# A change to a kernel

A Trainium2 kernel in Tile for eight cores. Each change is traced through the code before it is run; then its result is given, and at the end why.

## The inputs

From the reference program:

~~~python
kernel_name = 'mk_seq_preln_d2_jaxref_r8_7c849b'
~~~

The reference program's inputs, by name, type and shape, before any split over the cores:

~~~text
L0_attn_x: bfloat16 [2, 1024, 512]
L0_attn_Wq: bfloat16 [512, 512]
L0_attn_Wk: bfloat16 [512, 128]
L0_attn_Wv: bfloat16 [512, 128]
L0_attn_Wo: bfloat16 [512, 512]
L0_ffn_kernel: bfloat16 [512, 512]
L0_ffn_bias: bfloat16 [512]
L1_attn_qkv_w: bfloat16 [12288, 512]
L1_attn_out_w: bfloat16 [512, 4096]
L1_attn_gate_w: bfloat16 [4096, 512]
L1_attn_norm_w: bfloat16 [4096]
L1_ffn_W: bfloat16 [512, 512]
L1_ffn_b: bfloat16 [512]
L1_ffn_A: bfloat16 [64, 512]
L1_ffn_B: bfloat16 [512, 64]
L1_ffn_gate_w: bfloat16 [4, 512]
L1_ffn_gate_b: bfloat16 [4]
~~~

## The kernel

This version passes the check below. Parts that the changes do not touch are left out, as marked.

~~~python
import numpy as np
import ml_dtypes
# ... lines 3 to 8 stand in the diff
AX = mybir.AxisListType
G8 = [list(range(8))]
ALLC = ("core_a", "core_b", "hbm")
def input_shard_spec():
    return {
        "L0_attn_Wq": (None, ALLC),
        "L0_attn_Wk": (None, ALLC),
        "L0_attn_Wv": (None, ALLC),
        "L1_attn_qkv_w": (ALLC, None),
        "L1_attn_gate_w": (ALLC, None),
        "L1_attn_out_w": (None, ALLC),
        "L1_attn_norm_w": (ALLC,),
# ... lines 21 to 23 left out
def _tables():
# ... lines 25 to 28 left out
    rope = np.stack(
        [np.concatenate([cos16, sin16], 0), np.concatenate([cos16, cos16], 0), np.concatenate([sin16, sin16], 0)], 1
    )
    rope = np.tile(rope, (4, 1, 1))
# ... lines 33 to 44 left out
    tri = (diff >= 0).astype(np.float64)
    return (
# ... lines 47 to 49 left out
        _bf(np.concatenate([np.eye(128), tri], 1)),
    )
def kernel(tc, ins, outs):
    nc = tc.nc
    out = outs[0]
    rope_np, dec_np, sm_np, id_np = _tables()
    rope_d = nc.inline_tensor(rope_np, name="rope_tab")
    dec_d = nc.inline_tensor(dec_np, name="decay_tab")
    sm_d = nc.inline_tensor(sm_np, name="decay_small")
    id_d = nc.inline_tensor(id_np, name="ident_tri")
    x_d = ins["L0_attn_x"]
    pid = nc.sync.partition_id()
    import contextlib
# ... lines 63 to 69 stand in the diff
        def mm(shape=(128, 512), dt=F32, tag="mm"):
            return ps.tile(list(shape), dt, name=tag, tag=tag, bufs=PSB[tag])
        def r4(shape, name):
            return rp.tile(list(shape), BF, name=name, tag="r4")
        def load(name, shape, src, eng=nc.sync, dt=BF):
            t = cst.tile(shape, dt, name=name)
            eng.dma_start(out=t[:], in_=src)
            return t
        es.enter_context(
            tc.manual_schedule(
                engines={
                    mybir.EngineType.PE,
                    mybir.EngineType.Activation,
                    mybir.EngineType.DVE,
                    mybir.EngineType.Pool,
                    mybir.EngineType.SP,
                }
# ... lines 87 to 128 stand in the diff
        dsm = cst.tile([128, 8], F32, name="dsm")
# ... lines 130 to 138 stand in the diff
        nc.sync.dma_start(out=ag_n[0:64, :], in_=ins["L1_ffn_A"][:, :])
        nc.sync.dma_start(out=ag_n[64:68, :], in_=ins["L1_ffn_gate_w"][:, :])
        lb_n = load("lb_n", [128, 4, 64], ins["L1_ffn_B"].rearrange("(o p) r -> p o r", p=128))
        bias1 = load("bias1", [1, 512], ins["L1_ffn_b"].rearrange("(o n) -> o n", o=1))
        gb = load("gb", [1, 4], ins["L1_ffn_gate_b"].rearrange("(o n) -> o n", o=1))
# ... lines 144 to 222 stand in the diff
                    nc.tensor.matmul(
                        pvv[:, b, :], lhsT=xT[:, k, 128 * b : 128 * b + 128], rhs=wv[:, k, :], start=(k == 0), stop=(k == 3)
                    )
# ... lines 226 to 235 stand in the diff
                    for j in range(4):
                        nc.tensor.matmul(
                            po[:, q, j, :],
                            lhsT=pt[:, j, 128 * q : 128 * q + 128],
                            rhs=VA[bt, hk][:, ck, 0:17],
                            start=(c == 0 and q == 0 and j == 0),
                            stop=(c == nch - 1 and q == 3 and j == 3),
                            skip_group_check=True,
                        )
            prev = None
            for c in range(nch):
                hk, ck = divmod(c, 4)
                off = max(0, 128 * c - 512 * h)
                pt = r4([128, 4, 512], "a_pt")
                for j in range(4):
                    sp = mm(tag="s")
                    nc.tensor.matmul(
                        sp[:, off:512],
                        lhsT=KT[bt, hk][32 * j : 32 * j + 32, 128 * ck : 128 * ck + 128],
                        rhs=qt[32 * j : 32 * j + 32, off:512],
                        start=True,
                        stop=True,
                        tile_position=(32 * j, 0),
                    )
                    nc.scalar.activation(pt[:, j, off:512], sp[:, off:512], ACT.Exp, scale=0.25)
                    if j == 3 and hk == h:
                        nc.gpsimd.tensor_tensor(
                            out=pt[:, :, off : off + 128],
                            in0=pt[:, :, off : off + 128],
                            in1=tri.unsqueeze(1).to_broadcast([128, 4, 128]),
                            op=ALU.mult,
# ... lines 267 to 272 stand in the diff
            yield
            rc = wk2.tile([128, 4, 4], F32, name="a_rc")
            nc.vector.reciprocal(out=rc[:], in_=po[:, :, :, 16])
            ao = wk2.tile([128, 4, 4, 16], BF, name="a_ao", bufs=1)
# ... lines 277 to 282 stand in the diff
                    rec[:],
                    ao[:].rearrange("p b j d -> p b (j d)"),
                    remote_sem=cc.sems[0],
                    rearrange="R (S a) b c -> S (b a) R c",
                )
                cc.wait_inc(cc.sems[0], inc, acquire=[rec[:]])
            REC[bt, h] = rec
            yield
        x2t = {bt: cst.tile([128, 512], F32, name=f"x2_{bt}") for bt in range(2)}
        lb = cst.tile([64, 512], BF, name="lb")
        def norm_bf(src, sl, name, res, eps=1e-5):
            st = wk2.tile([128, 6], F32, name=name + "_st")
            mv = wk2.tile([128, 2], F32, name=name + "_mv")
            nc.vector.bn_stats(out=st[sl, :], in_=src)
            nc.vector.bn_aggr(out=mv[sl, :], in_=st[sl, :])
            r = rstd_of(mv[sl, 1:2], eps, sl, 1)
            yield
            y = wk2.tile([128, 512], BF, name=name + "_y", bufs=1)
            nc.vector.tensor_scalar(
                out=y[sl, :], in0=src, scalar1=mv[sl, 0:1], scalar2=r[sl, 0:1], op0=ALU.subtract, op1=ALU.mult
            )
            res.append(y)
        def stage_b(bt, h):
            rec = REC[bt, h]
            sl = slice(64 * h, 64 * h + 64)
            pt = mm((128, 4, 64), BF)
# ... lines 309 to 320 left out
            def tr(y, name):
                pt = mm((128, 4, 64), BF)
                for k in range(4):
                    nc.tensor.transpose(pt[:, k, :], y[sl, 128 * k : 128 * k + 128], ident[sl, sl])
                yT = wk2.tile([128, 4, 64], BF, name=name, bufs=1)
                nc.vector.tensor_copy(out=yT[:], in_=pt[:])
                return yT
            res = []
# ... lines 329 to 333 left out
            nc.tensor.matmul(p2[sl, :], lhsT=ones[0:1, 0:64], rhs=bias0[0:1, :], start=True, stop=False)
            for k in range(4):
                nc.tensor.matmul(p2[sl, :], lhsT=y1T[:, k, :], rhs=wf[:, k, :], start=False, stop=(k == 3))
            x2 = x2t[bt]
            nc.vector.tensor_tensor(out=x2[sl, :], in0=p2[sl, :], in1=x1[sl, :], op=ALU.add)
            yield from norm_bf(x2[sl, :], sl, "b2", res)
            yield
            hS = tr(res[1], "b_hS")
            hT = r4([128, 8, 4, 4, 16], "b_hR")
            hv = hT[:].rearrange("p r k b a -> p r (k b a)")
            with tc.collective(replica_groups=G8, shared_outs=[hv], sems=1) as cc:
                inc = cc.remote_dma_broadcast_einops(
                    hv, hS[:].rearrange("p k t -> p (k t)"), remote_sem=cc.sems[0], repeat="R p f -> S p R f"
                )
                cc.wait_inc(cc.sems[0], inc, acquire=[hv])
# ... lines 349 to 369 stand in the diff
        def prep_out():
            owT_l = r4([128, 4, 512], "wtmp")
            nws = cst.tile([128, 4], F32, name="nws")
            nc.vector.tensor_scalar(out=nws[:], in0=nw[:], scalar1=0.5, scalar2=None, op0=ALU.mult)
            for j in range(4):
                pt = mm((128, 4, 128), BF)
                for o in range(4):
                    nc.tensor.transpose(pt[:, o, :], ow_n[:, o, 128 * j : 128 * j + 128], ident)
                nc.vector.tensor_scalar(
                    out=owT_l[:, j, :],
                    in0=pt[:].rearrange("p o c -> p (o c)"),
                    scalar1=nws[:, j : j + 1],
                    scalar2=None,
# ... lines 383 to 395 stand in the diff
                for k in range(4):
                    nc.tensor.transpose(pt[:, k, :], w1_n[:, o, 128 * k : 128 * k + 128], ident)
                nc.vector.tensor_copy(out=w1T[:, :, 128 * o : 128 * o + 128], in_=pt[:])
                yield
            pt = mm((128, 4, 68), BF)
            for k in range(4):
                nc.tensor.transpose(pt[:, k, :], ag_n[:, 128 * k : 128 * k + 128], ident[0:68, 0:68])
            nc.vector.tensor_copy(out=agT[:], in_=pt[:])
            yield
            pt = mm((64, 4, 128), BF)
            for o in range(4):
                nc.tensor.transpose(pt[:, o, :], lb_n[:, o, :], ident)
            nc.vector.tensor_copy(out=lb[:], in_=pt[:].rearrange("p o c -> p (o c)"))
            yield
        gbuf = {bt: cst.tile([128, 2, 8, 256], BF, name=f"gbuf{bt}") for bt in range(2)}
        ssr = {bt: cst.tile([128, 8], F32, name=f"ssr{bt}") for bt in range(2)}
        kvst, GS, SSS = {}, {}, {}
        def chunk(n, tanh_silu):
            bt, h, c = n // 8, (n // 4) % 2, n % 4
            hC = HC[bt, h][:, c].rearrange("p k r a -> p k (r a)")
            T = {}
# ... lines 417 to 431 stand in the diff
                if name == "vn":
                    for k in range(4):
                        nc.tensor.matmul(
                            sp[:], lhsT=hC[:, k], rhs=wT[:, k, 2].rearrange("p j d -> p (j d)"), start=(k == 0), stop=(k == 3)
                        )
                else:
                    w = {"qT": wT[:, :, 0], "kT": wT[:, :, 1], "tg": gT[:]}[name]
                    for j in range(4):
                        for k in range(4):
                            nc.tensor.matmul(
                                sp[:, 128 * j : 128 * j + 128], lhsT=w[:, k, j, :], rhs=hC[:, k], start=(k == 0), stop=(k == 3)
                            )
                act(name, sp)
            first = h == 0 and c == 0
            last = h == 1 and c == 3
            def chain():
# ... lines 448 to 462 left out
                if not last:
                    pt = mm((128, 4, 128), BF, tag="ch")
# ... lines 465 to 472 left out
                po = mm((128, 4, 128), tag="ch")
# ... lines 474 to 504 left out
                if c == 3:
                    gb_ = gbuf[bt][:, h]
                    sr = ssr[bt][64 * h : 64 * h + 64, :].unsqueeze(2)
                    with tc.collective(replica_groups=G8, shared_outs=[gb_, sr], sems=1) as cc:
                        i1 = cc.remote_dma_broadcast_einops(
                            sr, sss[:], remote_sem=cc.sems[0], rearrange="R (S a) b c -> S (b a) R c"
                        )
                        i2 = cc.remote_dma_broadcast_einops(
                            gb_,
                            gs[:].rearrange("p s j b a -> p s (j b a)"),
                            remote_sem=cc.sems[0],
                            rearrange="R p S f -> S p R f",
                        )
# ... lines 518 to 600 stand in the diff
            for _ in range(n):
                if next(g, "end") == "end":
                    return False
            return True
# ... lines 605 to 648 stand in the diff
            for i, name in enumerate(("vn", "kT", "qT", "tg")):
                if n < 16:
                    unit(name)
# ... lines 652 to 664 stand in the diff
~~~

## The check

Each version is built for the chip and then run in the instruction-level simulator with its race detector on. The run must end, and the outputs must be finite and agree with the reference within bounds. A version can fail by a data race, a semaphore race, a deadlock, NaN or inf, wrong values, a read of memory that it has not written, or a refusal by the build. The simulator fills memory that was never written with NaN and refuses most reads of bytes that still belong to an earlier tile. Tile gives a tile its slot at its first write; tiles of one tag take their slots in the order in which the code first writes them, while other ready work may be reordered; a deadlock over slots is found when the kernel is built.

## Change 1, to the kernel above

~~~diff
--- before.py
+++ after.py
@@ -3,6 +3,8 @@
 from concourse import mybir
 import concourse.bass as bass
 F32 = mybir.dt.float32
+I32 = mybir.dt.int32
+ET = mybir.EngineType
 BF = mybir.dt.bfloat16
 ACT = mybir.ActivationFunctionType
 ALU = mybir.AluOpType
@@ -63,7 +65,7 @@
     with contextlib.ExitStack() as es:
         cst = es.enter_context(tc.sbuf_pool(name="cst", bufs=1))
         wk2 = es.enter_context(tc.sbuf_pool(name="wk2", bufs=2))
-        rp = es.enter_context(tc.sbuf_pool(name="rp", bufs=14))
+        rp = es.enter_context(tc.sbuf_pool(name="rp", bufs=13))
         wk3 = es.enter_context(tc.sbuf_pool(name="wk3", bufs=4))
         ps = es.enter_context(tc.psum_pool(name="ps", bufs=1))
         PSB = {"s": 2, "acc": 1, "qk": 2, "ch": 2, "mm": 1}
@@ -87,42 +89,49 @@
             )
         )
         xt = {}
-        def load_x(bt, h):
+        def load_x(bt, h, parts=1):
             t = r4([128, 4, 512], "x_in")
-            nc.sync.dma_start(out=t[:], in_=x_d[bt, 512 * h : 512 * h + 512, :].rearrange("(b p) d -> p b d", p=128))
+            w = 4 // parts
+            for i in range(parts):
+                lo = 512 * h + 128 * w * i
+                nc.sync.dma_start(
+                    out=t[:, w * i : w * i + w, :], in_=x_d[bt, lo : lo + 128 * w, :].rearrange("(b p) d -> p b d", p=128)
+                )
             xt[bt, h] = t
-        load_x(0, 0)
-        wq = load("wq", [128, 4, 64], ins["L0_attn_Wq"].rearrange("(k p) n -> p k n", p=128), nc.scalar)
-        wk = load("wk", [128, 4, 16], ins["L0_attn_Wk"].rearrange("(k p) n -> p k n", p=128), nc.scalar)
-        wv = load("wv", [128, 4, 16], ins["L0_attn_Wv"].rearrange("(k p) n -> p k n", p=128), nc.scalar)
-        idt = load("idt", [128, 256], id_d[:, :])
-        ident, tri = idt[:, 0:128], idt[:, 128:256]
-        rope = cst.tile([128, 2, 3, 512], BF, name="rope")
-        nc.sync.dma_start(out=rope[:, 0], in_=rope_d[:, :, 0:512])
-        load_x(0, 1)
-        nc.sync.dma_start(out=rope[:, 1], in_=rope_d[:, :, 512:1024])
-        wo = load("wo", [128, 4, 512], ins["L0_attn_Wo"].rearrange("(k p) n -> p k n", p=128))
-        xres = {bt: cst.tile([128, 512], BF, name=f"xres{bt}") for bt in range(2)}
-        def load_xres(bt):
-            for h in range(2):
-                for b in range(4):
-                    p = 64 * h + 16 * b
-                    v = x_d[bt, 512 * h + 128 * b : 512 * h + 128 * b + 128, :].rearrange("(s a) d -> s a d", s=8)
-                    nc.sync.dma_start(
-                        out=xres[bt][p : p + 16, :], in_=v[bass.ds(pid, 1), :, :].rearrange("s a d -> (s a) d")
-                    )
-        load_xres(0)
-        wf = load("wf", [128, 4, 512], ins["L0_ffn_kernel"].rearrange("(k p) n -> p k n", p=128))
-        bias0 = load("bias0", [1, 512], ins["L0_ffn_bias"].rearrange("(o n) -> o n", o=1))
         wn = []
-        for j in range(4):
+        def load_wn(j):
             t = r4([128, 4, 512], "wtmp")
             nc.sync.dma_start(
                 out=t[:, 0:3, :], in_=ins["L1_attn_qkv_w"][384 * j : 384 * j + 384, :].rearrange("(c p) d -> p c d", p=128)
             )
             nc.sync.dma_start(out=t[:, 3, :], in_=ins["L1_attn_gate_w"][128 * j : 128 * j + 128, :])
             wn.append(t)
+        load_x(0, 0, 4)
+        wq = load("wq", [128, 4, 64], ins["L0_attn_Wq"].rearrange("(k p) n -> p k n", p=128), nc.scalar)
+        wk = load("wk", [128, 4, 16], ins["L0_attn_Wk"].rearrange("(k p) n -> p k n", p=128), nc.scalar)
+        wv = load("wv", [128, 4, 16], ins["L0_attn_Wv"].rearrange("(k p) n -> p k n", p=128), nc.scalar)
+        idt = load("idt", [128, 256], id_d[:, :])
+        ident, tri = idt[:, 0:128], idt[:, 128:256]
+        load_wn(0)
+        rope = cst.tile([128, 2, 3, 512], BF, name="rope")
+        nc.sync.dma_start(out=rope[:, 0], in_=rope_d[:, :, 0:512])
+        load_x(0, 1)
+        nc.sync.dma_start(out=rope[:, 1], in_=rope_d[:, :, 512:1024])
+        load_wn(1)
+        wo = load("wo", [128, 4, 512], ins["L0_attn_Wo"].rearrange("(k p) n -> p k n", p=128))
+        xres = {bt: cst.tile([128, 512], BF, name=f"xres{bt}") for bt in range(2)}
+        def load_xres(bt):
+            v = x_d[bt].rearrange("(hb s a) d -> s hb a d", s=8, a=16)
+            nc.sync.dma_start(out=xres[bt][:], in_=v[bass.ds(pid, 1)].rearrange("s hb a d -> (s hb) a d"))
+        load_xres(0)
         load_x(1, 0)
+        load_wn(2)
+        wf = load("wf", [128, 4, 512], ins["L0_ffn_kernel"].rearrange("(k p) n -> p k n", p=128))
+        bias0 = load("bias0", [1, 512], ins["L0_ffn_bias"].rearrange("(o n) -> o n", o=1))
+        load_wn(3)
+        ow_n = r4([128, 4, 512], "wtmp")
+        nc.sync.dma_start(out=ow_n[:], in_=ins["L1_attn_out_w"].rearrange("(o p) c -> p o c", p=128))
+        nw = load("nw", [128, 4], ins["L1_attn_norm_w"].rearrange("(j p) -> p j", p=128))
         load_x(1, 1)
         dec = cst.tile([128, 2, 4, 128], BF, name="dec")
         nc.sync.dma_start(out=dec[:], in_=dec_d[bass.ds(pid, 1), :, :, :, :].rearrange("c p t j n -> (c p) t j n"))
@@ -130,9 +139,6 @@
         nc.sync.dma_start(out=dsm[:], in_=sm_d[bass.ds(pid, 1), :, :].rearrange("c p j -> (c p) j"))
         dmask, qdec, kdec, bdec = dec[:, 0], dec[:, 1], dsm[:, 0:4], dsm[:, 4:8]
         load_xres(1)
-        ow_n = r4([128, 4, 512], "wtmp")
-        nc.sync.dma_start(out=ow_n[:], in_=ins["L1_attn_out_w"].rearrange("(o p) c -> p o c", p=128))
-        nw = load("nw", [128, 4], ins["L1_attn_norm_w"].rearrange("(j p) -> p j", p=128))
         w1_n = r4([128, 4, 512], "wtmp")
         nc.sync.dma_start(out=w1_n[:], in_=ins["L1_ffn_W"].rearrange("(o p) d -> p o d", p=128))
         ag_n = cst.tile([68, 512], BF, name="ag_n")
@@ -144,79 +150,119 @@
         mhalf = cst.tile([128, 4], F32, name="mhalf")
         nc.gpsimd.memset(mhalf[:], -0.5)
         ones = cst.tile([128, 128], BF, name="ones")
-        nc.gpsimd.memset(ones[:], 1.0)
+        nc.vector.memset(ones[:], 1.0)
+        bones = cst.tile([128, 4], BF, name="bones")
+        nc.vector.memset(bones[:], 0.0)
+        for j in range(4):
+            nc.vector.memset(bones[32 * j : 32 * j + 32, j : j + 1], 1.0)
         VA = {}
         for bt in range(2):
             for h in range(2):
                 VA[bt, h] = cst.tile([128, 4, 32], BF, name=f"va{bt}{h}")
-                nc.gpsimd.memset(VA[bt, h][:], 1.0)
-        wqp = cst.tile([128, 4, 4, 32], BF, name="wqp")
-        wq4 = wq[:].rearrange("p k (j d) -> p k j d", j=4)
+                nc.vector.memset(VA[bt, h][:], 1.0)
+        warm = r4([128, 512], "warm")
+        nc.vector.memset(warm[:], 0.0)
+        wqp = cst.tile([128, 16, 32], BF, name="wqp")
+        wq4 = wq[:].rearrange("p k (j d) -> p (k j) d", j=4)
         wkp = cst.tile([128, 2, 4, 8, 16], BF, name="wkp")
-        for k in range(4):
-            nc.vector.tensor_copy(out=wqp[:, k, :, 0:16], in_=wq4[:, k])
-            nc.vector.tensor_scalar(
-                out=wqp[:, k, :, 16:32:2], in0=wq4[:, k, :, 1::2], scalar1=-1.0, scalar2=None, op0=ALU.mult
-            )
-            nc.vector.tensor_copy(out=wqp[:, k, :, 17:32:2], in_=wq4[:, k, :, 0::2])
-        for k in range(4):
-            nc.vector.tensor_copy(out=wkp[:, 0, k], in_=wk[:, k, :].unsqueeze(1).to_broadcast([128, 8, 16]))
-            nc.vector.tensor_scalar(
-                out=wkp[:, 1, k, :, 0::2],
-                in0=wk[:, k, 1::2].unsqueeze(1).to_broadcast([128, 8, 8]),
-                scalar1=-1.0,
-                scalar2=None,
-                op0=ALU.mult,
-            )
-            nc.vector.tensor_copy(out=wkp[:, 1, k, :, 1::2], in_=wk[:, k, 0::2].unsqueeze(1).to_broadcast([128, 8, 8]))
+        nc.gpsimd.tensor_copy(out=wkp[:, 0], in_=wk[:].unsqueeze(2).to_broadcast([128, 4, 8, 16]))
+        nc.gpsimd.tensor_scalar(
+            out=wkp[:, 1, :, :, 0::2],
+            in0=wk[:, :, 1::2].unsqueeze(2).to_broadcast([128, 4, 8, 8]),
+            scalar1=-1.0,
+            scalar2=None,
+            op0=ALU.mult,
+        )
+        nc.gpsimd.tensor_copy(out=wkp[:, 1, :, :, 1::2], in_=wk[:, :, 0::2].unsqueeze(2).to_broadcast([128, 4, 8, 8]))
+        nc.gpsimd.tensor_copy(out=wqp[:, :, 0:16], in_=wq4)
+        nc.gpsimd.tensor_scalar(out=wqp[:, :, 16:32:2], in0=wq4[:, :, 1::2], scalar1=-1.0, scalar2=None, op0=ALU.mult)
+        nc.gpsimd.tensor_copy(out=wqp[:, :, 17:32:2], in_=wq4[:, :, 0::2])
         def rstd_of(mv, eps, sl, n):
             r = wk3.tile([128, 4], F32, name="rstd")
             nc.vector.tensor_scalar(out=r[sl, 0:n], in0=mv, scalar1=eps, scalar2=None, op0=ALU.add)
             nc.gpsimd.tensor_tensor(out=r[sl, 0:n], in0=r[sl, 0:n], in1=mhalf[sl, 0:n], op=ALU.pow)
             return r
-        KT, QT, REC, HC = {}, {}, {}, {}
-        def a_prep(bt, h):
+        def evict(eng, out, in_, scale=None):
+            if eng == "a":
+                nc.scalar.activation(out, in_, ACT.Copy, scale=1.0 if scale is None else scale)
+            elif scale is None:
+                nc.vector.tensor_copy(out=out, in_=in_)
+            else:
+                nc.vector.tensor_scalar(out=out, in0=in_, scalar1=scale, scalar2=None, op0=ALU.mult)
+        KT, QT, REC, HC, AO, KMX = {}, {}, {}, {}, {}, {}
+        def a_prep(bt, h, ev="vvvv"):
             x = xt[bt, h]
             st = wk2.tile([128, 4, 6], F32, name="a_st")
             mv = wk2.tile([128, 4, 2], F32, name="a_mv")
             for b in range(4):
                 nc.vector.bn_stats(out=st[:, b, :], in_=x[:, b, :])
                 nc.vector.bn_aggr(out=mv[:, b, :], in_=st[:, b, :])
-                yield
+                if b == 1:
+                    yield
             r = rstd_of(mv[:, :, 1], 1e-5, slice(0, 128), 4)
+            yield
+            xn = r4([128, 4, 512], "a_xn")
+            if "a" in ev:
+                nmr = wk2.tile([128, 4], F32, name="a_nmr")
+                nc.vector.scalar_tensor_tensor(
+                    out=nmr[:], in0=mv[:, :, 0], scalar=-1.0, in1=r[:, 0:4], op0=ALU.mult, op1=ALU.mult
+                )
+            for b in range(4):
+                if ev[b] == "a":
+                    nc.scalar.activation(
+                        xn[:, b, :], x[:, b, :], ACT.Identity, bias=nmr[:, b : b + 1], scale=r[:, b : b + 1]
+                    )
+                else:
+                    nc.vector.tensor_scalar(
+                        out=xn[:, b, :],
+                        in0=x[:, b, :],
+                        scalar1=mv[:, b, 0:1],
+                        scalar2=r[:, b : b + 1],
+                        op0=ALU.subtract,
+                        op1=ALU.mult,
+                    )
+                if b == 1:
+                    yield
             yield
             xT = r4([128, 4, 512], "a_xT")
             for b in range(4):
-                xn = wk2.tile([128, 512], BF, name="a_xn")
-                nc.vector.tensor_scalar(
-                    out=xn[:], in0=x[:, b, :], scalar1=mv[:, b, 0:1], scalar2=r[:, b : b + 1], op0=ALU.subtract, op1=ALU.mult
-                )
                 pt = mm((128, 4, 128), BF, tag="qk")
                 for k in range(4):
-                    nc.tensor.transpose(pt[:, k, :], xn[:, 128 * k : 128 * k + 128], ident)
-                nc.vector.tensor_copy(out=xT[:, :, 128 * b : 128 * b + 128], in_=pt[:])
+                    nc.tensor.transpose(pt[:, k, :], xn[:, b, 128 * k : 128 * k + 128], ident)
+                evict(ev[b], xT[:, :, 128 * b : 128 * b + 128], pt[:])
                 yield
             pk, pk2 = mm(tag="ch"), mm(tag="ch")
-            for dst, w in ((pk, wkp[:, 0]), (pk2, wkp[:, 1])):
-                for k in range(4):
-                    nc.tensor.matmul(
-                        dst[:], lhsT=w[:, k].rearrange("p a b -> p (a b)"), rhs=xT[:, k, :], start=(k == 0), stop=(k == 3)
-                    )
             kt = cst.tile([128, 512], BF, name=f"kt{bt}{h}")
             t1 = wk2.tile([128, 512], F32, name="a_t1", bufs=1)
             t2 = wk2.tile([128, 512], F32, name="a_t2", bufs=1)
-            nc.vector.tensor_tensor(out=t1[:], in0=pk[:], in1=rope[:, h, 1], op=ALU.mult)
-            yield
+            for i, dst in ((0, pk), (1, pk2)):
+                for k in range(4):
+                    nc.tensor.matmul(
+                        dst[:],
+                        lhsT=wkp[:, i, k].rearrange("p a b -> p (a b)"),
+                        rhs=xT[:, k, :],
+                        start=(k == 0),
+                        stop=(k == 3),
+                    )
+                    if k == 1:
+                        yield
+                nc.vector.tensor_tensor(out=(t1, t2)[i][:], in0=dst[:], in1=rope[:, h, 1 + i], op=ALU.mult)
+                yield
+            (nc.vector if (bt, h) == (0, 0) else nc.gpsimd).tensor_tensor(out=kt[:], in0=t1[:], in1=t2[:], op=ALU.add)
             pq = mm(tag="qk")
             for k in range(4):
                 nc.tensor.matmul(
-                    pq[:], lhsT=wqp[:, k].rearrange("p a b -> p (a b)"), rhs=xT[:, k, :], start=(k == 0), stop=(k == 3)
-                )
-            nc.vector.tensor_tensor(out=t2[:], in0=pk2[:], in1=rope[:, h, 2], op=ALU.mult)
-            nc.gpsimd.tensor_tensor(out=kt[:], in0=t1[:], in1=t2[:], op=ALU.add)
-            yield
-            qt = wk3.tile([128, 512], BF, name="a_qt")
+                    pq[:],
+                    lhsT=wqp[:, 4 * k : 4 * k + 4].rearrange("p a b -> p (a b)"),
+                    rhs=xT[:, k, :],
+                    start=(k == 0),
+                    stop=(k == 3),
+                )
+                if k == 1:
+                    yield
+            qt = cst.tile([128, 512], BF, name=f"qt{bt}{h}")
             nc.vector.tensor_tensor(out=qt[:], in0=pq[:], in1=rope[:, h, 0], op=ALU.mult)
+            yield
             pvv = mm((128, 4, 16), tag="qk")
             for b in range(4):
                 for k in range(4):
@@ -226,10 +272,101 @@
             nc.vector.tensor_copy(out=VA[bt, h][:, :, 0:16], in_=pvv[:])
             KT[bt, h], QT[bt, h] = kt, qt
             yield
+        LIMIT = 60.0
+        def a_flag(bt, h):
+            sqq = wk2.tile([128, 512], BF, name="a_sqq", bufs=1)
+            sqk = wk2.tile([32, 512], BF, name="a_sqk", bufs=1)
+            nc.gpsimd.tensor_tensor(out=sqk[:], in0=KT[bt, h][0:32, :], in1=KT[bt, h][0:32, :], op=ALU.mult)
+            nc.gpsimd.tensor_tensor(out=sqq[:], in0=QT[bt, h][:], in1=QT[bt, h][:], op=ALU.mult)
+            yield
+            pn = mm((128, 20), tag="mm")
+            for b in range(4):
+                nc.tensor.matmul(
+                    pn[:, 4 * b : 4 * b + 4], lhsT=sqq[:, 128 * b : 128 * b + 128], rhs=bones[:], start=True, stop=True
+                )
+                nc.tensor.matmul(
+                    pn[:, 16 + b : 17 + b], lhsT=sqk[:, 128 * b : 128 * b + 128], rhs=ones[0:32, 0:1], start=True, stop=True
+                )
+            mc = wk2.tile([128, 2], BF, name="a_mc")
+            nc.vector.tensor_reduce(out=mc[:, 0:1], in_=pn[:, 0:16], axis=AX.X, op=ALU.max)
+            nc.vector.tensor_reduce(out=mc[:, 1:2], in_=pn[:, 16:20], axis=AX.X, op=ALU.max)
+            yield
+            pf = mm((1, 2, 128), tag="mm")
+            for i in range(2):
+                nc.tensor.matmul(pf[:, i, :], lhsT=mc[:, i : i + 1], rhs=ident, start=True, stop=True)
+            kq = cst.tile([1, 2], F32, name=f"kq{bt}{h}")
+            nc.vector.tensor_reduce(out=kq[:], in_=pf[:], axis=AX.X, op=ALU.max)
+            if h == 1:
+                nc.vector.tensor_tensor(out=kq[:, 1:2], in0=kq[:, 1:2], in1=KMX[bt, 0][:, 1:2], op=ALU.max)
+            KMX[bt, h] = kq
+            fl = wk2.tile([1, 1], F32, name="a_fl")
+            fi = cst.tile([1, 1], I32, name=f"fi{bt}{h}")
+            nc.vector.tensor_tensor(out=fl[:], in0=kq[:, 0:1], in1=kq[:, 1:2], op=ALU.mult)
+            nc.vector.tensor_scalar(out=fi[:], in0=fl[:], scalar1=2.0 * (4.0 * LIMIT) ** 2, scalar2=None, op0=ALU.is_gt)
+            KMX[bt, h, "f"] = fi
+            yield
+        def a_exact(bt, h, ao):
+            pl = mm((128, 128), BF, tag="mm")
+            nc.tensor.transpose(pl[:], tri, ident)
+            neg = wk2.tile([128, 128], F32, name="x_neg", bufs=1)
+            nc.vector.tensor_scalar(out=neg[:], in0=pl[:], scalar1=1e30, scalar2=-1e30, op0=ALU.mult, op1=ALU.add)
+            for q in range(4):
+                nb = 4 * h + q + 1
+                for j in range(4):
+                    js = slice(32 * j, 32 * j + 32)
+                    sn = rp.tile([128, 1024], F32, name="x_sn", tag="r4")
+                    for hk in range(h + 1):
+                        n = min(nb - 4 * hk, 4)
+                        sp = mm(tag="s")
+                        nc.tensor.matmul(
+                            sp[:, 0 : 128 * n],
+                            lhsT=QT[bt, h][js, 128 * q : 128 * q + 128],
+                            rhs=KT[bt, hk][js, 0 : 128 * n],
+                            start=True,
+                            stop=True,
+                            tile_position=(32 * j, 0),
+                        )
+                        full = n - 1 if hk == h else n
+                        if full:
+                            nc.vector.tensor_copy(out=sn[:, 512 * hk : 512 * hk + 128 * full], in_=sp[:, 0 : 128 * full])
+                        if hk == h:
+                            nc.vector.tensor_tensor(
+                                out=sn[:, 512 * hk + 128 * full : 512 * hk + 128 * n],
+                                in0=sp[:, 128 * full : 128 * n],
+                                in1=neg[:],
+                                op=ALU.add,
+                            )
+                    mx = wk2.tile([128, 2], F32, name="x_mx", bufs=1)
+                    nc.vector.tensor_reduce(out=mx[:, 0:1], in_=sn[:, 0 : 128 * nb], axis=AX.X, op=ALU.max)
+                    nc.vector.tensor_scalar(out=mx[:, 1:2], in0=mx[:, 0:1], scalar1=-0.25, scalar2=None, op0=ALU.mult)
+                    pb = r4([128, 8, 128], "x_pb")
+                    nc.scalar.activation(
+                        pb[:, 0:nb, :].rearrange("p b k -> p (b k)"), sn[:, 0 : 128 * nb], ACT.Exp, bias=mx[:, 1:2], scale=0.25
+                    )
+                    pbt = r4([128, 8, 128], "x_pbt")
+                    for b0 in range(0, nb, 4):
+                        n = min(nb - b0, 4)
+                        pt = mm((128, 4, 128), BF, tag="qk")
+                        for b in range(n):
+                            nc.tensor.transpose(pt[:, b, :], pb[:, b0 + b, :], ident)
+                        nc.vector.tensor_copy(out=pbt[:, b0 : b0 + n, :], in_=pt[:, 0:n, :])
+                    po = mm((128, 17), tag="mm")
+                    for b in range(nb):
+                        nc.tensor.matmul(
+                            po[:],
+                            lhsT=pbt[:, b, :],
+                            rhs=VA[bt, b // 4][:, b % 4, 0:17],
+                            start=(b == 0),
+                            stop=(b == nb - 1),
+                        )
+                    rc = wk2.tile([128, 1], F32, name="x_rc", bufs=1)
+                    nc.vector.reciprocal(out=rc[:], in_=po[:, 16:17])
+                    nc.vector.tensor_scalar(out=ao[:, q, j, :], in0=po[:, 0:16], scalar1=rc[:], scalar2=None, op0=ALU.mult)
         def a_attn(bt, h):
             qt = QT[bt, h]
             po = mm((128, 4, 4, 17), tag="acc")
             nch = 4 * h + 4
+            flag = a_flag(bt, h)
             def pv(c, pt):
                 hk, ck = divmod(c, 4)
                 for q in range(max(0, c - 4 * h), 4):
@@ -267,6 +404,8 @@
                         )
                     if j == 2 and prev is not None:
                         pv(c - 1, prev)
+                    if j == 3 and c < 3:
+                        next(flag)
                     yield
                 prev = pt
             pv(nch - 1, prev)
@@ -277,6 +416,11 @@
             nc.vector.tensor_tensor(
                 out=ao[:], in0=po[:, :, :, 0:16], in1=rc[:].unsqueeze(3).to_broadcast([128, 4, 4, 16]), op=ALU.mult
             )
+            unsafe = nc.values_load(
+                KMX[bt, h, "f"][0:1, 0:1], engines=[ET.PE, ET.Activation, ET.DVE], min_val=0, max_val=1
+            )
+            with tc.If(unsafe > 0):
+                a_exact(bt, h, ao)
             rec = wk2.tile([64, 8, 64], BF, name="a_rec")
             with tc.collective(replica_groups=G8, shared_outs=[rec[:]], sems=1) as cc:
                 inc = cc.remote_dma_broadcast_einops(
@@ -349,21 +493,20 @@
             yield
             yield
             hC = r4([128, 4, 4, 8, 16], "hC")
+            HC[bt, h] = hC
             for b in range(4):
                 nc.vector.tensor_copy(out=hC[:, b], in_=hT[:, :, :, b].rearrange("p r k a -> p k r a"))
                 if b % 2:
                     yield
-            HC[bt, h] = hC
         wT = cst.tile([128, 4, 3, 4, 128], BF, name="wT")
         gT = cst.tile([128, 4, 4, 128], BF, name="gT")
-        def prep_qkv():
-            for j in range(4):
-                for c in range(4):
-                    pt = mm((128, 4, 128), BF, tag="qk")
-                    for k in range(4):
-                        nc.tensor.transpose(pt[:, k, :], wn[j][:, c, 128 * k : 128 * k + 128], ident)
-                    nc.vector.tensor_copy(out=wT[:, :, c, j, :] if c < 3 else gT[:, :, j, :], in_=pt[:])
-                    yield
+        def prep_qkv(j, ev="vvvv", tag="mm"):
+            for c in range(4):
+                pt = mm((128, 4, 128), BF, tag=tag)
+                for k in range(4):
+                    nc.tensor.transpose(pt[:, k, :], wn[j][:, c, 128 * k : 128 * k + 128], ident)
+                evict(ev[c], wT[:, :, c, j, :] if c < 3 else gT[:, :, j, :], pt[:], 0.5)
+                yield
         owT = cst.tile([128, 8, 4, 512], BF, name="owT")
         w1T = cst.tile([128, 4, 512], BF, name="w1T")
         agT = cst.tile([128, 4, 68], BF, name="agT")
@@ -383,13 +526,14 @@
                     op0=ALU.mult,
                 )
                 yield
-            ov = owT[:].rearrange("p r j o -> p r (j o)")
-            with tc.collective(replica_groups=G8, shared_outs=[ov], sems=1) as cc:
-                inc = cc.remote_dma_broadcast_einops(
-                    ov, owT_l[:].rearrange("p j o -> p (j o)"), remote_sem=cc.sems[0], repeat="R p f -> S p R f"
-                )
-                cc.wait_inc(cc.sems[0], inc, acquire=[ov])
-            yield
+            for j in range(4):
+                ov = owT[:, :, j, :]
+                with tc.collective(replica_groups=G8, shared_outs=[ov], sems=1) as cc:
+                    inc = cc.remote_dma_broadcast_einops(
+                        ov, owT_l[:, j, :], remote_sem=cc.sems[0], repeat="R p f -> S p R f"
+                    )
+                    cc.wait_inc(cc.sems[0], inc, acquire=[ov])
+                yield
         def prep_ffn():
             for o in range(4):
                 pt = mm((128, 4, 128), BF)
@@ -417,15 +561,14 @@
             def act(name, sp):
                 t = wk2.tile([128, 512], BF, name="c_" + name)
                 if name == "tg":
-                    nc.scalar.activation(t[:], sp[:], ACT.Tanh, scale=0.5)
+                    nc.scalar.activation(t[:], sp[:], ACT.Tanh)
                     nc.gpsimd.tensor_scalar(out=t[:], in0=t[:], scalar1=1.0, scalar2=None, op0=ALU.add)
                 elif tanh_silu:
                     u = wk2.tile([128, 512], BF, name="c_u")
-                    nc.scalar.activation(u[:], sp[:], ACT.Tanh, scale=0.5)
-                    nc.vector.tensor_scalar(out=u[:], in0=u[:], scalar1=0.5, scalar2=0.5, op0=ALU.mult, op1=ALU.add)
-                    nc.vector.tensor_tensor(out=t[:], in0=u[:], in1=sp[:], op=ALU.mult)
+                    nc.scalar.activation(u[:], sp[:], ACT.Tanh)
+                    nc.vector.scalar_tensor_tensor(out=t[:], in0=u[:], scalar=1.0, in1=sp[:], op0=ALU.add, op1=ALU.mult)
                 else:
-                    nc.scalar.activation(t[:], sp[:], ACT.Silu)
+                    nc.scalar.activation(t[:], sp[:], ACT.Silu, scale=2.0)
                 T[name] = t
             def unit(name):
                 sp = mm(tag="qk")
@@ -518,83 +661,100 @@
                         cc.wait_inc(cc.sems[0], i1 + i2, acquire=[gb_, sr])
                 yield
             return unit, chain
-        def stage_d(bt):
+        def stage_d(bt, half=None):
+            sl = slice(0, 128) if half is None else slice(64 * half, 64 * half + 64)
+            rows = sl.stop - sl.start
+            ss = wk2.tile([128, 1], F32, name="d_ss")
+            nc.vector.tensor_reduce(out=ss[sl], in_=ssr[bt][sl, :], axis=AX.X, op=ALU.add)
+            nc.vector.tensor_scalar(out=ss[sl], in0=ss[sl], scalar1=1.0 / 4096, scalar2=1e-5, op0=ALU.mult, op1=ALU.add)
+            nc.gpsimd.tensor_tensor(out=ss[sl], in0=ss[sl], in1=mhalf[sl, 0:1], op=ALU.pow)
             po = mm(tag="acc")
-            n = 0
-            for R in range(8):
-                for j in range(4):
-                    for h in range(2):
-                        nc.tensor.matmul(
-                            po[64 * h : 64 * h + 64, :],
-                            lhsT=gbuf[bt][:, h, R, 64 * j : 64 * j + 64],
-                            rhs=owT[:, R, j, :],
-                            start=(n == 0),
-                            stop=(n == 31),
-                        )
-                    n += 1
-                if R % 2:
+            nn = 32 if half is None else 16
+            for n in range(nn):
+                for t in range(2):
+                    R, j = n // 4, n % 4
+                    if half is not None:
+                        R += 4 * t
+                    nc.tensor.matmul(
+                        po[64 * t : 64 * t + 64, :],
+                        lhsT=gbuf[bt][:, t if half is None else half, R, 64 * j : 64 * j + 64],
+                        rhs=owT[:, R, j, :],
+                        start=(n == 0),
+                        stop=(n == nn - 1),
+                    )
+                if n % 4 == 3:
                     yield
-            ss = wk2.tile([128, 1], F32, name="d_ss")
-            nc.vector.tensor_reduce(out=ss[:], in_=ssr[bt][:], axis=AX.X, op=ALU.add)
-            nc.vector.tensor_scalar(out=ss[:], in0=ss[:], scalar1=1.0 / 4096, scalar2=1e-5, op0=ALU.mult, op1=ALU.add)
-            nc.gpsimd.tensor_tensor(out=ss[:], in0=ss[:], in1=mhalf[:, 0:1], op=ALU.pow)
             x3 = wk2.tile([128, 512], F32, name="d_x3", bufs=1)
-            nc.vector.scalar_tensor_tensor(out=x3[:], in0=po[:], scalar=ss[:], in1=x2t[bt][:], op0=ALU.mult, op1=ALU.add)
+            if half is None:
+                nc.vector.scalar_tensor_tensor(
+                    out=x3[:], in0=po[:], scalar=ss[:], in1=x2t[bt][:], op0=ALU.mult, op1=ALU.add
+                )
+            else:
+                sc_ = wk2.tile([128, 1], F32, name="d_ss2")
+                other = slice(64 - 64 * half, 128 - 64 * half)
+                nc.vector.tensor_copy(out=sc_[other], in_=ss[sl])
+                nc.vector.scalar_tensor_tensor(
+                    out=x3[sl], in0=po[sl, :], scalar=ss[sl], in1=x2t[bt][sl, :], op0=ALU.mult, op1=ALU.add
+                )
+                nc.vector.scalar_tensor_tensor(
+                    out=x3[sl], in0=po[other, :], scalar=sc_[other], in1=x3[sl], op0=ALU.mult, op1=ALU.add
+                )
             res = []
-            yield from norm_bf(x3[:], slice(0, 128), "d", res)
+            yield from norm_bf(x3[sl, :], sl, "d", res)
             y = res[0]
             yield
             pt = mm((128, 4, 128), BF)
             for k in range(4):
-                nc.tensor.transpose(pt[:, k, :], y[:, 128 * k : 128 * k + 128], ident)
+                nc.tensor.transpose(pt[:, k, 0:rows], y[sl, 128 * k : 128 * k + 128], ident[sl, sl])
             yT = wk2.tile([128, 4, 128], BF, name="d_yT", bufs=1)
-            nc.vector.tensor_copy(out=yT[:], in_=pt[:])
+            nc.vector.tensor_copy(out=yT[:, :, 0:rows], in_=pt[:, :, 0:rows])
             yield
             pa = mm((128, 68), tag="s")
             for k in range(4):
-                nc.tensor.matmul(pa[:], lhsT=yT[:, k, :], rhs=agT[:, k, :], start=(k == 0), stop=False)
-            nc.tensor.matmul(pa[:, 64:68], lhsT=ones[0:1, :], rhs=gb[0:1, :], start=False, stop=True)
+                nc.tensor.matmul(pa[sl], lhsT=yT[:, k, 0:rows], rhs=agT[:, k, :], start=(k == 0), stop=False)
+            nc.tensor.matmul(pa[sl, 64:68], lhsT=ones[0:1, 0:rows], rhs=gb[0:1, :], start=False, stop=True)
             pw = mm(tag="acc")
-            nc.tensor.matmul(pw[:], lhsT=ones[0:1, :], rhs=bias1[0:1, :], start=True, stop=False)
+            nc.tensor.matmul(pw[sl], lhsT=ones[0:1, 0:rows], rhs=bias1[0:1, :], start=True, stop=False)
             for k in range(4):
-                nc.tensor.matmul(pw[:], lhsT=yT[:, k, :], rhs=w1T[:, k, :], start=False, stop=False)
+                nc.tensor.matmul(pw[sl], lhsT=yT[:, k, 0:rows], rhs=w1T[:, k, :], start=False, stop=False)
             yield
             sc = wk2.tile([128, 4], F32, name="d_sc")
-            nc.vector.tensor_copy(out=sc[:], in_=pa[:, 64:68])
+            nc.vector.tensor_copy(out=sc[sl], in_=pa[sl, 64:68])
             mx = wk2.tile([128, 2], F32, name="d_mx")
-            m01, m23 = mx[:, 0:1], mx[:, 1:2]
+            m01, m23 = mx[sl, 0:1], mx[sl, 1:2]
             c_ = wk2.tile([128, 4], F32, name="d_c")
-            nc.vector.tensor_tensor(out=mx[:], in0=sc[:, 0:4:2], in1=sc[:, 1:4:2], op=ALU.max)
+            nc.vector.tensor_tensor(out=mx[sl], in0=sc[sl, 0:4:2], in1=sc[sl, 1:4:2], op=ALU.max)
             m123 = wk2.tile([128, 1], F32, name="d_m123")
             m012 = wk2.tile([128, 1], F32, name="d_m012")
-            nc.vector.tensor_tensor(out=m123[:], in0=m23, in1=sc[:, 1:2], op=ALU.max)
-            nc.vector.tensor_tensor(out=m012[:], in0=m01, in1=sc[:, 2:3], op=ALU.max)
-            nc.vector.tensor_tensor(out=c_[:, 0:1], in0=m123[:], in1=sc[:, 0:1], op=ALU.is_gt)
-            nc.vector.tensor_tensor(out=c_[:, 1:2], in0=m23, in1=m01, op=ALU.is_gt)
-            nc.vector.tensor_tensor(out=c_[:, 2:3], in0=sc[:, 3:4], in1=m012[:], op=ALU.is_gt)
+            nc.vector.tensor_tensor(out=m123[sl], in0=m23, in1=sc[sl, 1:2], op=ALU.max)
+            nc.vector.tensor_tensor(out=m012[sl], in0=m01, in1=sc[sl, 2:3], op=ALU.max)
+            nc.vector.tensor_tensor(out=c_[sl, 0:1], in0=m123[sl], in1=sc[sl, 0:1], op=ALU.is_gt)
+            nc.vector.tensor_tensor(out=c_[sl, 1:2], in0=m23, in1=m01, op=ALU.is_gt)
+            nc.vector.tensor_tensor(out=c_[sl, 2:3], in0=sc[sl, 3:4], in1=m012[sl], op=ALU.is_gt)
             xa = wk2.tile([128, 64], BF, name="d_xa")
-            nc.vector.tensor_copy(out=xa[:, 0:8], in_=pa[:, 0:8])
+            nc.vector.tensor_copy(out=xa[sl, 0:8], in_=pa[sl, 0:8])
             for i, (lo, hi) in enumerate(((8, 16), (16, 32), (32, 64))):
                 nc.vector.tensor_scalar(
-                    out=xa[:, lo:hi], in0=pa[:, lo:hi], scalar1=c_[:, i : i + 1], scalar2=None, op0=ALU.mult
+                    out=xa[sl, lo:hi], in0=pa[sl, lo:hi], scalar1=c_[sl, i : i + 1], scalar2=None, op0=ALU.mult
                 )
             yield
             px = mm((64, 128), BF)
-            nc.tensor.transpose(px[:], xa[:], ident)
+            nc.tensor.transpose(px[:, 0:rows], xa[sl], ident[sl, sl])
             xaT = wk2.tile([64, 128], BF, name="d_xaT")
-            nc.vector.tensor_copy(out=xaT[:], in_=px[:])
-            yield
-            nc.tensor.matmul(pw[:], lhsT=xaT[:], rhs=lb[:], start=False, stop=True)
+            nc.vector.tensor_copy(out=xaT[:, 0:rows], in_=px[:, 0:rows])
+            yield
+            nc.tensor.matmul(pw[sl], lhsT=xaT[:, 0:rows], rhs=lb[:], start=False, stop=True)
             fin = wk2.tile([128, 512], BF, name="d_fin", bufs=1)
-            nc.vector.tensor_tensor(out=fin[:], in0=pw[:], in1=x3[:], op=ALU.add)
-            allf = gbuf[0][:].rearrange("p h r f -> p (h r f)").rearrange("p (r f) -> p r f", r=8)
+            nc.vector.tensor_tensor(out=fin[sl], in0=pw[sl], in1=x3[sl], op=ALU.add)
+            allf = gbuf[0][:].rearrange("p h r f -> p (h r f)").rearrange("p (r f) -> p r f", r=8)[sl]
             with tc.collective(replica_groups=G8, shared_outs=[allf], sems=1) as cc:
-                inc = cc.remote_dma_broadcast_einops(allf, fin[:], remote_sem=cc.sems[0], repeat="R p f -> S p R f")
+                inc = cc.remote_dma_broadcast_einops(allf, fin[sl], remote_sem=cc.sems[0], repeat="R p f -> S p R f")
                 cc.wait_inc(cc.sems[0], inc, acquire=[allf])
-            for hb in range(8):
-                nc.sync.dma_start(
+            for i in range(rows // 16):
+                hb = sl.start // 16 + i
+                (nc.sync if i % 2 == 0 or half is None else nc.scalar).dma_start(
                     out=out[bt, 128 * hb : 128 * hb + 128, :].rearrange("(r a) f -> a r f", a=16),
-                    in_=allf[16 * hb : 16 * hb + 16, :, :],
+                    in_=allf[16 * i : 16 * i + 16, :, :],
                 )
             yield
         def step(g, n=1):
@@ -605,44 +765,87 @@
         def drain(g):
             while step(g):
                 pass
-        def weave(main, *others):
-            while step(main):
-                for g, n in others:
-                    step(g, n)
         def seq(*fs):
             for f in fs:
                 yield from f()
-        drain(a_prep(0, 0))
+        def pause(n):
+            for _ in range(n):
+                yield
+        pwm = mm(tag="s")
+        for i in range(8):
+            nc.tensor.matmul(pwm[:], lhsT=warm[:, 0:128], rhs=warm[:], start=True, stop=True)
+        p00 = a_prep(0, 0, "vava")
+        q0 = prep_qkv(0, "aaaa")
+        step(p00, 2)
+        step(q0, 2)
+        step(p00, 2)
+        step(p00, 4)
         p01 = a_prep(0, 1)
-        weave(a_attn(0, 0), (p01, 1))
+        step(p01, 1)
+        step(p00, 1)
+        step(q0, 1)
+        drain(p00)
+        drain(q0)
+        step(p01, 1)
+        at00 = a_attn(0, 0)
+        for i in range(16):
+            step(at00)
+            if i >= 1:
+                step(p01)
         drain(p01)
         at01 = a_attn(0, 1)
-        preps = seq(prep_qkv, lambda: a_prep(1, 0), lambda: a_prep(1, 1))
-        step(at01, 4)
+        step(at00)
+        step(at01, 3)
+        drain(at00)
+        fill = seq(
+            lambda: prep_qkv(1),
+            lambda: a_prep(1, 0),
+            lambda: prep_qkv(2),
+            lambda: a_prep(1, 1),
+            lambda: prep_qkv(3),
+            prep_out,
+            prep_ffn,
+        )
+        for i in range(4):
+            step(at01)
+            step(fill)
         b00 = stage_b(0, 0)
-        weave(b00, (at01, 2), (preps, 2))
-        weave(at01, (preps, 1))
-        drain(preps)
+        live = True
+        for n in (1, 3, 1, 1, 3, 1):
+            step(b00)
+            for _ in range(n):
+                step(at01)
+                step(fill)
+        step(b00, 2)
+        while step(at01):
+            step(fill, 1)
+        step(fill, 2)
+        step(b00)
         at1 = seq(lambda: a_attn(1, 0), lambda: a_attn(1, 1))
-        lat = seq(lambda: stage_b(0, 1), lambda: stage_b(1, 0), prep_out, prep_ffn, lambda: stage_b(1, 1), lambda: stage_d(0))
-        lat_gate = {"b10": False}
         NT = 4
-        prev = None
-        at_live = True
-        emitted_lat = 0
-        def lat_ready():
+        lat = seq(
+            lambda: stage_b(0, 1),
+            lambda: stage_b(1, 0),
+            lambda: stage_b(1, 1),
+            lambda: pause(4),
+            lambda: stage_d(0),
+            lambda: pause(2),
+            lambda: stage_d(1, 0),
+        )
+        def lat_ready(n):
             if (0, 1) not in HC:
                 return True
-            if (1, 0) not in HC and (1, 0) not in REC:
+            if (1, 0) not in REC:
+                return False
+            if (1, 0) in HC and (1, 1) not in REC:
                 return False
             return True
-        lat_live = True
+        prev = None
         for n in range(17):
-            cur = None
             if n < 16:
                 bt, h = n // 8, (n // 4) % 2
                 while (bt, h) not in HC:
-                    if not lat_ready() or ((1, 1) not in REC and (bt, h) == (1, 1)):
+                    if not lat_ready(n):
                         step(at1)
                     step(lat)
                 unit, chain = chunk(n, n < NT)
@@ -652,13 +855,19 @@
                 if prev is not None:
                     step(prev)
                 if n < NT:
+                    step(fill, 1)
                     step(at1, 3)
                 if n == NT - 1 and i == 3:
+                    drain(fill)
                     drain(at1)
-                if lat_ready() and not (n >= 16):
+                if n == 0 and i == 0:
+                    step(b00)
+                elif n == 0 and i == 1:
+                    drain(b00)
+                elif lat_ready(n) and n < 16:
                     step(lat)
             if prev is not None:
                 drain(prev)
             prev = chain() if n < 16 else None
         drain(lat)
-        drain(stage_d(1))
+        drain(stage_d(1, 1))
~~~

### Trace

1. Hunks in order.
 - Names I32 and ET. `rp` goes from 14 to 13 slots of tag "r4".
 - `load_x` in parts; `load_wn(j)` spread among the loads; one-DMA `load_xres`; `ow_n`/`nw` moved earlier.
 - `bones` and `warm` are new; memsets move to DVE; `wqp` is reshaped to [128,16,32] and built on Pool with `wkp`.
 - `evict`; `a_prep` with `a_xn` in r4, new yields, and `qt` in cst.
 - `a_flag`, `a_exact`: PSUM tags "mm", "s", "qk"; r4 tiles `x_sn`, `x_pb`, `x_pbt`. `a_attn` runs the flag and a `tc.If`.
 - `HC` set before the copies; `prep_qkv(j, ev, tag)` scaled by 0.5; `prep_out` with four collectives; activations rescaled.
 - `stage_d(bt, half)`.
 - New driver: warm matmuls, `fill`, `b00`, `at1`, `lat`, chunk loop.

2. r4 sizes. `x_sn` is 1024·4 = 4096 B, and [128,4,512] BF is 4096 B, so the slot stays 4096 B. The initial first writes are x(0,0), wn0, x(0,1), wn1, x(1,0), wn2, wn3, ow_n, x(1,1), w1_n and warm: 11 tiles. `a_xn` and `a_xT` of (0,0) make 13. The next one reuses a slot: warm ends with the eight warm matmuls, and x(0,0) ends with its `a_xn` writes. No block at the start.

3. Rescaling. wT and gT now hold 0.5·w, so sp is half its former value. `ACT.Tanh` without scale gives tanh(s/2); (tanh+1)·sp = (tanh(s/2)+1)·s/2, which is silu. `ACT.Silu, scale=2.0` gives silu(s). Consistent.

4. `load_xres`. Row index = hb·128 + s·16 + a. Old partition p = 64h+16b+a took token 512h+128b+16·pid+a. With hb = 4h+b the new DMA gives partition 16·hb+a. The same.

5. Acc slot (one buffer). `at00` takes 16 steps, a 17th runs `pv(3)`, and `step(at01,3)` emits only c=0, j=0..2, which write no `po`. `drain(at00)` then reads po. The first `pv` of `at01` comes at c=1, j=2. Closed by `if j == 2 and prev is not None`.

6. The flag. `if j == 3 and c < 3: next(flag)` makes three calls, and `a_flag` has three yields. `KMX[bt, h, "f"]` is set before the third yield. For h=1, `KMX[bt, 0]` was set at c=2 of `a_attn(bt, 0)`. Closed. pn and pf take the single "mm" bank and are read before the yield.

7. `stage_d` half. Both t groups of po use `start=(n == 0)`, on partitions 0-63 and 64-127, different quadrants, so one clear does not touch the other by the Trainium skill's PSUM page. With half=0 the second multiply-add has `in0=po[other, :]` in PSUM, `scalar=sc_[other]` in SBUF at partition 64 and `in1=x3[sl]` in SBUF at partition 0. Question: is this legal? The Trainium skill's VectorE page says that the compiler back end compares the start partitions of the SBUF inputs of a `scalar_tensor_tensor`, pointer scalar included, and refuses when they differ. Here they differ, 64 against 0. Whether the check here runs that back-end pass is not printed. This stays a possible refusal.

8. The driver now decides when weights are ready, because the old `drain(preps)` is gone. Question: who writes every j of `wT` before the first chunk reads it?
 The read: `unit("vn")` uses `rhs=wT[:, k, 2].rearrange("p j d -> p (j d)")`, all of j=0..3. The units "kT", "qT" and "tg" loop `for j in range(4)`.
 The writes: j=0 by `q0`, drained; j=1, 2, 3 by the `prep_qkv` entries of `fill`.

9. Yields of `fill`. `prep_qkv`: four each. `a_prep`: bn b=1 (1), after rstd (2), xn b=1 (3), after xn (4), four transposes (8), two for pk (10), two for pk2 (12), pq k=1 (13), after qt (14), end (15). So `prep_qkv(1)` is steps 1-4, `a_prep(1,0)` 5-19, `prep_qkv(2)` 20-23, `a_prep(1,1)` 24-38, `prep_qkv(3)` 39-42. `seq` adds no yields of its own. The write of `wT[:, :, 2, 3]` is in step 41.

10. Steps of `fill` before the chunk loop. `for i in range(4)`: 4. The tuple (1,3,1,1,3,1): 10, total 14. `while step(at01): step(fill, 1)`: `at01` has nch = 8, so 32 yields, one after the last `pv`, one at the end: 34. It has used 3+4+10 = 17, so the loop is true 17 times: fill at 31. `step(fill, 2)`: 33.

11. The chunk loop. `stage_b` has left-out lines, so the exact yield at which `HC[0, 0]` is set cannot be counted. The wait loop `while (bt, h) not in HC` steps only `at1` and `lat`, never `fill`, so the count of 33 holds at n=0 in any case. With i=0, `unit("vn")` is emitted before `step(fill, 1)`. At 33, fill is in the tenth step of `a_prep(1,1)`; step 39 has not begun. No earlier line writes j=3 of `wT`: the tile is in `cst`, without a memset, and its only printed writer is `evict(ev[c], wT[:, :, c, j, :] ...)`.

12. Later units of n=0: "kT" is emitted with fill at 34, "qT" at 35, "tg" at 36. All read j=3 of `wT` or `gT` unwritten. n=1 starts at 37 and its "vn" again precedes step 41. Could Tile move the write up? The write comes later in code order, so the tracked relation is a write after the read; it is ordered behind it, and the read sees what was there before. Followed to the failure.

13. Other reads of the same kind. `a_attn(1,1)` needs `QT[1, 1]`, set in fill step 38. `a_attn(1,0)` has 18 yields, so the 19th step of `at1` falls in the seventh unit iteration, when fill has reached 40. That closes. `prep_out` and `prep_ffn` finish at `drain(fill)` with n=3, before `stage_d(0)`.

14. `wqp`: `wq4` as (k j) has 16 rows, and `wqp[:, 4*k : 4*k + 4]` picks the four j of k. The slices 0:16, 16:32:2 and 17:32:2 cover all 32. Pool touches only SBUF. Closed.

15. Weighing. The read of `wT[..., 2, 3, :]` and its fellows ahead of `prep_qkv(3)` follows from counts and holds on every schedule. The never-written bytes are filled with NaN. The mixed start partitions of step 7 could be met earlier, at the build, but depend on a pass not printed here. Forecast: the run fails at the first chunk's matmul on unwritten weights.

Verdict before the run: it reads memory that it has not written, or goes out of bounds (chance of passing: 6 in 100).

### Result

The version deadlocked.

~~~text
concourse.bass_interp.DeadlockException: Deadlock detected!
Tile x_sn_573 (needed by I-568, BassTileConditionalBlock from kernel.py::422) is waiting for a slot of tag 'r4' of pool 'rp' (bufs=13); only 8 of that tag's slots are held (by a_pt_542, wtmp_134, wtmp_144, wtmp_151, wtmp_154, wtmp_165, x_in_142, x_in_158), but this control-flow block can't start until as many are free as its body uses.
If the tiles on a line above must be live at the same time, raise bufs= for their tag or give some of them another tag.
Core 0, ins I-925, InstRemoteDMABroadcastHostgenTriggerAnt from kernel.py::426 deadlocked waiting for instruction I-820, InstTensorScalarPtr from kernel.py::364 to complete in instruction I-925
Core 0, ins I-925, InstRemoteDMABroadcastHostgenTriggerAnt from kernel.py::426 deadlocked waiting for instruction I-644, InstTensorScalarPtr from kernel.py::364 to complete in instruction I-925
Core 0, ins I-925, InstRemoteDMABroadcastHostgenTriggerAnt from kernel.py::426 deadlocked waiting 
~~~

## Trying a fix

The message: conditional block I-568 cannot start because `x_sn_573` lacks `r4` room; 8 of 13 slots are held. The cut tail only waits behind it. Recounted, the holders are wn1 to wn3, `ow_n`, `w1_n`, x(1,0), x(1,1) and `a_pt_542`, which `step(at01, 3)` likely opened before `drain(at00)`. Their last uses follow the block, and the block must start whole. Change 1 put `x_sn`, `x_pb` and `x_pbt`, 48 tiles per body, into `r4`. Five free slots are too few for that body. This repair uses tags that nothing holds across a block; those shared with `stage_d`, which follows all attention, cost little space. Second, trace steps 10 to 12 hold: `fill` stands at 33 and `prep_qkv(3)` ends at 42, so `step(fill, 2)` becomes 11.

~~~diff
--- before.py
+++ after.py
@@ -315,5 +315,5 @@
                 for j in range(4):
                     js = slice(32 * j, 32 * j + 32)
-                    sn = rp.tile([128, 1024], F32, name="x_sn", tag="r4")
+                    sn = wk2.tile([128, 1024], F32, name="x_sn", tag="x_sn", bufs=1)
                     for hk in range(h + 1):
                         n = min(nb - 4 * hk, 4)
@@ -340,24 +340,28 @@
                     nc.vector.tensor_reduce(out=mx[:, 0:1], in_=sn[:, 0 : 128 * nb], axis=AX.X, op=ALU.max)
                     nc.vector.tensor_scalar(out=mx[:, 1:2], in0=mx[:, 0:1], scalar1=-0.25, scalar2=None, op0=ALU.mult)
-                    pb = r4([128, 8, 128], "x_pb")
-                    nc.scalar.activation(
-                        pb[:, 0:nb, :].rearrange("p b k -> p (b k)"), sn[:, 0 : 128 * nb], ACT.Exp, bias=mx[:, 1:2], scale=0.25
-                    )
-                    pbt = r4([128, 8, 128], "x_pbt")
+                    po = mm((128, 17), tag="mm")
                     for b0 in range(0, nb, 4):
                         n = min(nb - b0, 4)
+                        pb = wk2.tile([128, 4, 128], BF, name="x_pb", tag="x_pb", bufs=1)
+                        nc.scalar.activation(
+                            pb[:, 0:n, :].rearrange("p b k -> p (b k)"),
+                            sn[:, 128 * b0 : 128 * (b0 + n)],
+                            ACT.Exp,
+                            bias=mx[:, 1:2],
+                            scale=0.25,
+                        )
                         pt = mm((128, 4, 128), BF, tag="qk")
                         for b in range(n):
-                            nc.tensor.transpose(pt[:, b, :], pb[:, b0 + b, :], ident)
-                        nc.vector.tensor_copy(out=pbt[:, b0 : b0 + n, :], in_=pt[:, 0:n, :])
-                    po = mm((128, 17), tag="mm")
-                    for b in range(nb):
-                        nc.tensor.matmul(
-                            po[:],
-                            lhsT=pbt[:, b, :],
-                            rhs=VA[bt, b // 4][:, b % 4, 0:17],
-                            start=(b == 0),
-                            stop=(b == nb - 1),
-                        )
+                            nc.tensor.transpose(pt[:, b, :], pb[:, b, :], ident)
+                        pbt = wk2.tile([128, 4, 128], BF, name="x_pbt", tag="x_pbt", bufs=1)
+                        nc.vector.tensor_copy(out=pbt[:, 0:n, :], in_=pt[:, 0:n, :])
+                        for b in range(n):
+                            nc.tensor.matmul(
+                                po[:],
+                                lhsT=pbt[:, b, :],
+                                rhs=VA[bt, b0 // 4][:, b, 0:17],
+                                start=(b0 + b == 0),
+                                stop=(b0 + b == nb - 1),
+                            )
                     rc = wk2.tile([128, 1], F32, name="x_rc", bufs=1)
                     nc.vector.reciprocal(out=rc[:], in_=po[:, 16:17])
@@ -685,5 +689,5 @@
                 if n % 4 == 3:
                     yield
-            x3 = wk2.tile([128, 512], F32, name="d_x3", bufs=1)
+            x3 = wk2.tile([128, 512], F32, name="d_x3", tag="x_sn", bufs=1)
             if half is None:
                 nc.vector.scalar_tensor_tensor(
@@ -707,5 +711,5 @@
             for k in range(4):
                 nc.tensor.transpose(pt[:, k, 0:rows], y[sl, 128 * k : 128 * k + 128], ident[sl, sl])
-            yT = wk2.tile([128, 4, 128], BF, name="d_yT", bufs=1)
+            yT = wk2.tile([128, 4, 128], BF, name="d_yT", tag="x_pb", bufs=1)
             nc.vector.tensor_copy(out=yT[:, :, 0:rows], in_=pt[:, :, 0:rows])
             yield
@@ -745,5 +749,5 @@
             yield
             nc.tensor.matmul(pw[sl], lhsT=xaT[:, 0:rows], rhs=lb[:], start=False, stop=True)
-            fin = wk2.tile([128, 512], BF, name="d_fin", bufs=1)
+            fin = wk2.tile([128, 512], BF, name="d_fin", tag="x_pbt", bufs=1)
             nc.vector.tensor_tensor(out=fin[sl], in0=pw[sl], in1=x3[sl], op=ALU.add)
             allf = gbuf[0][:].rearrange("p h r f -> p (h r f)").rearrange("p (r f) -> p r f", r=8)[sl]
@@ -820,5 +824,5 @@
         while step(at01):
             step(fill, 1)
-        step(fill, 2)
+        step(fill, 11)
         step(b00)
         at1 = seq(lambda: a_attn(1, 0), lambda: a_attn(1, 1))
~~~

No `r4` tile remains in the block, and its new tags are free at each of the four blocks. Shared with `stage_d`, they add 2048 B per partition; the printed tiles leave 2976 B against the passing kernel. `fill` reaches 42 before the first "vn", and `QT[1, 1]` comes at 38. Risks: PSUM tags "s", "qk" and "mm" must also be free, which left-out `stage_b` lines may upset, and the mixed partitions in `stage_d`. Passing is somewhat likelier than not. Chance of passing: 60 in 100.

The patched version passed the check.

The run confirms that the build accepts the body and the simulator finds no fault; the patched version was not run on a chip. It cures the fault: the body draws nothing from "r4". Given up are the buffers that let iterations of `a_exact` overlap, and nine `fill` steps woven among the chunks. `step(fill, 11)` was not run alone, so its need rests on the count.

## Why change 1 failed

The deciding rule comes from the message: a control-flow block starts only when as many slots of a tag are free as the tiles first written in its body use. The message does not say why the eight slots stay held; that follows from the code, since a tile keeps its slot until its last reader, and the last readers of these eight come after the block. Before the change `a_attn` had no `tc.If`, so ordinary rotation of "r4" was enough. The second rule is that a read takes what earlier code has written; `drain(preps)` ahead of the chunks used to assure that for `wT`. The build stops while the instructions are being ordered, so no program exists and nothing reaches a chip.

The trace in hindsight. No step examined the slots of the conditional body. Step 1 lists "r4 tiles `x_sn`, `x_pb`, `x_pbt`" and step 2 counts only the first 13 tiles, ending "No block at the start". That holds for the loads, but the tiles inside `tc.If` were not counted. Step 6 passed through `a_attn` and checked the flag only.

Steps 8 to 12 recount correctly, but the build stopped before that read could be run. The patched version lacks it: `step(fill, 11)` brings `fill` to 42 before the first "vn". Step 15 erred in calling it the failure met first.

The patched version leaves the mixed start partitions of step 7 in place and passes, so this check does not refuse them. The Trainium skill's VectorE page says that the compiler back end refuses such SBUF inputs.

To carry over. When a change puts tile allocations inside a `tc.If` body, find for each of their tags how many slots they use and compare it with the slots free at that point, leaving out those held by tiles whose last reader comes later in the code. The number of tiles created is not itself the demand: the patched body creates 16 `x_sn` tiles with `bufs=1` and passes.
